# Normalised chunked gated attention with decay, then top-8 expert gating

A Trainium2 kernel in raw Bass, and a series of changes to it. Each change is traced through the code, then its result is given.

The kernel keeps the normalised input transposed as bf16 high and low parts, XTH and XTL, and works through eight groups of heads, each in sixteen chunks of 128 tokens. PE, ACT, Pool, DVE and SP each run their own program per step n: three peeled steps, a `Fori` over seven groups, and the last steps. Fourteen weight pieces per group pass through the two slots of STAGE: SP loads a piece, ACT copies its high part into WH, and Pool or DVE writes the remainder into WL. During the steps of one block, `fill` computes keys, queries, values and gates of the next block in PSUM banks, and `mm3` forms each product from three bf16 matmuls. Counting semaphores order everything, and `Sem.at` turns a group and an index into the awaited count.

## The inputs

The reference program's inputs, by name, type and shape:

~~~text
L0_attn_hidden_states: float32 [1, 2048, 512]
L0_attn_Wq: float32 [4096, 512]
L0_attn_Wk: float32 [1024, 512]
L0_attn_Wv: float32 [1024, 512]
L0_attn_Wo: float32 [512, 4096]
L0_attn_Wg: float32 [4096, 512]
L0_attn_Win: float32 [32, 512]
L0_attn_dt_bias: float32 [32]
L0_attn_A_log_bias: float32 [32]
L0_attn_gnorm_w: float32 [128]
L0_ffn_router_weight: float32 [64, 512]
L0_ffn_router_bias: float32 [64]
L0_ffn_expert_bias: float32 [64, 512]
~~~

## The kernel

This version passes the check below. Parts that the changes do not touch are left out, as marked.

~~~python
from contextlib import ExitStack
import numpy as np
import concourse.bass as bass
from concourse import mybir
F32 = mybir.dt.float32
BF16 = mybir.dt.bfloat16
ALU = mybir.AluOpType
ACT = mybir.ActivationFunctionType
AX = mybir.AxisListType
P = 128
HID = 512
KT = HID // P
H, KVH = 32, 8
G = H // KVH
L = 2048
NCH = L // P
BLK = 4
TB = BLK * P
NB = L // TB
NE = 64
TOPK = 8
EPS = 1e-5
FAR = 1.0e30
GW = G * P
NPIECE = 2 + 3 * G
PK, PQ, PV_, PG, PO = 0, 1, 1 + G, 2 + G, 2 + 2 * G
NFILL = 2 + 2 * G
PEEL = 3
FILLS = {0: {"A": 0, "B": 1, "C": 2}, 1: {"A": 3, "B": 4, "C": 5}, 2: {"A": 6, "B": 7}, 3: {"A": 8, "B": 9}}
FILL_BANK = (0, 1, 2, 1, 0, 1, 2, 0, 2, 1)
OUT_BANK = (0, 2, 1, 2)
OUT_BANK_END = {10: 1, 11: 2, 12: 0, 13: 1, 14: 0, 15: 1}
AFTER_FILL = {0: 3, 1: 2, 3: 2, 5: 2, 7: 3, 8: 2}
AFTER_FILL_PEELED = {0: 3, 1: 3, 2: 3, 3: 2, 4: 4, 5: 2, 6: 4, 7: 3}
HI = {9: (0, 1), 10: (2, 3), 11: (4, 5), 12: (6, 7), 13: (8, 9), 17: (10, 11), 18: (12, 13)}
LO_POOL = {n: HI[n][:1] for n in HI}
LO_DVE = {n: HI[n][1:] for n in HI}
LOADS = {3: (0, 1), 9: (2, 3), 10: (4, 5), 11: (6, 7), 12: (8, 9), 13: (10, 11), 17: (12, 13)}
POOL_LO = [i for n in sorted(LO_POOL) for i in LO_POOL[n]]
DVE_LO = [i for n in sorted(LO_DVE) for i in LO_DVE[n]]
def steps(last):
    return range(PEEL, NCH if last else NCH + PEEL)
def weights_at(when, n, last):
    return () if last else when.get(n if n >= PEEL else n + NCH, ())
def filled(n, last):
    return {} if last and n // BLK == NB - 1 else FILLS[n % BLK]
def use_of(b, item):
    return NFILL * b + item
def z_turn(n, last=False):
    return n + 1 + min((max(n - 1, 0) + BLK - 1) // BLK, NB - 1 if last else 2 * NB)
def k_turn(b):
    return (BLK + 1) * (b - 1) + 3 if b else 0
def fill_bank(use):
    b, item = divmod(use, NFILL)
    return FILL_BANK[item] if b else (item + 2) % 3
def out_bank(n, last):
    return OUT_BANK_END[n] if last and n in OUT_BANK_END else OUT_BANK[(n + 2) % BLK]
def cs_event(n):
    return n - (n + 1) // NCH
def in_event(n):
    return n - n // NCH - 1
def build(nc, x, cos, sin, masks, wall, rwt, rb, eb2, wint, dtb, alog, gn, out):
    rows_dram = nc.dram_tensor("rows_dram", (NCH, KVH, GW), F32).ap()
    with ExitStack() as ctx:
        def sb(name, shape, dt=F32):
            return ctx.enter_context(nc.sbuf_tensor(name, shape, dt))
        class Sem:
            def __init__(self, name, per=0, before=0, free=0):
                self.sem = ctx.enter_context(nc.semaphore(name))
                self.per, self.base, self.free = per, before + free, free
            def at(self, g, idx):
                assert self.base + idx >= 0 or (isinstance(g, int) and g * self.per + self.base + idx >= 0), "waits are above zero"
                return g * self.per + (self.base + idx + 1)
        ACC = sb("ACC", [P, NCH, HID])
        XTH = sb("XTH", [P, KT, L], BF16)
        XTL = sb("XTL", [P, KT, L], BF16)
        COS = sb("COS", [P, L])
        SIN = sb("SIN", [P, L])
        WH = sb("WH", [P, NPIECE, HID], BF16)
        WL = sb("WL", [P, NPIECE, HID], BF16)
        STAGE = sb("STAGE", [P, 2, HID])
        EG = sb("EG", [P, NCH * H])
        WJ = sb("WJ", [P, NCH * H])
        DT = sb("DT", [P, NCH * H])
        DCH = sb("DCH", [P, NCH * H])
        NG = sb("NG", [P, NCH * H])
        ROWS = sb("ROWS", [P, 2, GW])
        AFTER = sb("AFTER", [P, P])
        IDF = sb("IDF", [P, P])
        IDB = sb("IDB", [P, P], BF16)
        HALF = sb("HALF", [P, G])
        EPSC = sb("EPSC", [P, G])
        GNH = sb("GNH", [P, 1])
        RWT = sb("RWT", [P, KT, NE])
        RB = sb("RB", [P, NE])
        EBH = sb("EBH", [P, HID], BF16)
        EBL = sb("EBL", [P, HID], BF16)
        BS = sb("BS", [P, 2, BLK, 6])
        MV = sb("MV", [P, 2, BLK, 2])
        VE = sb("VE", [P, 2, BLK])
        RSTD = sb("RSTD", [P, 2, BLK])
        NMR = sb("NMR", [P, 2, BLK])
        BANK = [ctx.enter_context(nc.psum_tensor(f"B{i}", [P, 512], F32)) for i in range(8)]
        RING = (BANK[0], BANK[1], BANK[3])
        B_S, B_PV, B_IN, B_CS, B_T = BANK[2], *BANK[4:8]
        LOGITS, TURNED, MIX, DOTS = BANK[0], BANK[1], BANK[2:6], BANK[6]
        def memory(stack, tensors):
            return [stack.enter_context(nc.sbuf_tensor(name, shape, dt)) for name, shape, dt in tensors]
        with ExitStack() as over:
            MASKS, ONES, DTB, ALOG, SPD, GF, NGT = memory(over, (
                ("MASKS", [P, 3, P], F32), ("ONES", [P, P], F32), ("DTB", [P, H], F32), ("ALOG", [P, H], F32),
                ("SPD", [P, 2, 7, BLK * H], F32), ("GF", [P, NCH * H], F32), ("NGT", [P, NB, P], F32)))
        PF = sb("PF", [P, GW])
        PH = sb("PH", [P, 2, GW], BF16)
        PL = sb("PL", [P, 2, GW], BF16)
        WVF = sb("WVF", [P, G, P])
        WVH = sb("WVH", [P, GW], BF16)
        WVL = sb("WVL", [P, GW], BF16)
        YF = sb("YF", [P, GW])
        SS = sb("SS", [P, G])
        RM = sb("RM", [P, G])
        RR = sb("RR", [P, G])
        ZTH = sb("ZTH", [P, 2, GW], BF16)
        ZTL = sb("ZTL", [P, 2, GW], BF16)
        ST = sb("ST", [P, GW])
        STH = sb("STH", [P, GW], BF16)
        STL = sb("STL", [P, GW], BF16)
        with ExitStack() as over:
            (XN, XNT, LG, MX, MR, NM, EX, SUM, MK, WU, S8, RC, HRC, WS, WN, WHL, WT, WINF, WINH, WINL,
             EBF, GN) = memory(over, (
                ("XN", [P, 2, BLK, HID], F32), ("XNT", [P, BLK, HID], F32),
                ("LG", [P, BLK, NE], F32), ("MX", [P, BLK, TOPK], F32), ("MR", [P, BLK, NE], F32), ("NM", [P, BLK], F32),
                ("EX", [P, BLK, NE], F32), ("SUM", [P, BLK], F32), ("MK", [P, BLK, NE], F32), ("WU", [P, BLK, NE], F32),
                ("S8", [P, BLK], F32), ("RC", [P, BLK], F32), ("HRC", [P, BLK], F32), ("WS", [P, BLK], F32),
                ("WN", [P, BLK, NE], F32), ("WHL", [P, BLK, 2 * NE], BF16), ("WT", [P, BLK, P], BF16),
                ("WINF", [P, KT, H], F32), ("WINH", [P, KT, H], BF16), ("WINL", [P, KT, H], BF16),
                ("EBF", [P, HID], F32), ("GN", [P, 1], F32)))
        QS = sb("QS", [P, 2, TB])
        QF = sb("QF", [P, G, TB])
        QH = sb("QH", [P, 2, G, TB], BF16)
        QL = sb("QL", [P, 2, G, TB], BF16)
        KH = sb("KH", [P, 2, TB], BF16)
        KL = sb("KL", [P, 2, TB], BF16)
        KDH = sb("KDH", [P, 2, TB], BF16)
        KDL = sb("KDL", [P, 2, TB], BF16)
        VF = sb("VF", [P, 2, TB])
        VH = sb("VH", [P, 2, TB], BF16)
        VL = sb("VL", [P, 2, TB], BF16)
        G2 = sb("G2", [P, BLK + 1, GW])
        KF = sb("KF", [P, TB])
        LTF, TRIF = MASKS[:, 0, :], MASKS[:, 1, :]
# ... lines 152 to 211 left out
        block = ctx.enter_context(nc.Block())
        def wl_of(piece):
            return (wl_pool, POOL_LO.index(piece)) if piece in POOL_LO else (wl_dve, DVE_LO.index(piece))
        def mm3(out_, ah, al, bh, bl, first, last):
            nc.tensor.matmul(out_, ah, bh, start=first, stop=False)
            nc.tensor.matmul(out_, ah, bl, start=False, stop=False)
            return nc.tensor.matmul(out_, al, bh, start=False, stop=last)
# ... lines 219 to 224 left out
        def _(sp):
# ... lines 226 to 234 left out
            def load_piece(g, i, before):
                if not (isinstance(g, int) and i < 2):
                    signal, k = wl_of((i - 2) % NPIECE)
                    sp.wait_ge(signal.sem, signal.at(before if i < 2 else g, k))
                sp.dma_start(STAGE[:, i % 2, :], wall[g, i] if isinstance(g, int)
                             else wall[bass.ds(g, 1), i].rearrange("a p n -> (a p) n")).then_inc(w_landed[i % 2].sem, 16)
# ... lines 241 to 258 left out
            def step(g, n, last):
                if not (last and n >= NCH - 3):
                    load_rows(g, n + 3)
                for i in weights_at(LOADS, n, last):
                    load_piece(g + 1 if n >= PEEL else g, i, g)
            for n in range(PEEL):
                step(0, n, False)
            with sp.Fori(0, KVH - 1) as g:
# ... lines 267 to 279 left out
        def dve_stats(dve, w, f, chunks=range(BLK)):
# ... lines 281 to 286 left out
            A = chunks_of(f)
# ... lines 288 to 305 left out
        def act_normalise(act, w, f):
# ... lines 307 to 313 left out
            A = chunks_of(f)
# ... lines 315 to 317 left out
        def pe_turn(pe, f):
            for i in range(BLK):
# ... lines 320 to 324 left out
                elif f % NB:
                    pe.wait_ge(f_xnt.sem, f_xnt.at(f - 1, i))
                for k in range(KT):
                    ins = nc.tensor.transpose(MIX[i][:, k * P:(k + 1) * P], XN[:, f % 2, i, k * P:(k + 1) * P], IDF[:, :])
                ins.then_inc(f_tp.sem, 1)
# ... lines 330 to 333 left out
        def pe_logits(pe, f):
            if f:
                pe.wait_ge(f_l.sem, f_l.at(f - 1, 0))
            for i in range(BLK):
                pe.wait_ge(f_xnt.sem, f_xnt.at(f, i))
                for k in range(KT):
                    ins = nc.tensor.matmul(LOGITS[:, i * NE:(i + 1) * NE], XNT[:, i, k * P:(k + 1) * P], RWT[:, k, :],
                                           start=(k == 0), stop=(k == KT - 1))
            ins.then_inc(f_lg.sem, 1)
        def dve_gate(dve, f):
# ... lines 344 to 380 left out
        def pe_weights(pe, f):
            pe.wait_ge(f_gate.sem, f_gate.at(f, 8))
            WTP = TURNED[:, 0:256].bitcast(BF16)
# ... lines 384 to 397 left out
        def dve_scaled(dve, f):
            A = chunks_of(f)
# ... lines 400 to 403 left out
        def dve_add(dve, f):
            A = chunks_of(f)
# ... lines 406 to 415 left out
        def pool_sum(pool, f, i):
            pool.wait_ge(f_ax.sem, f_ax.at(f, i))
            A = chunks_of(f)
            nc.gpsimd.tensor_tensor(A[:, i, :], A[:, i, :], XN[:, f % 2, i, :], ALU.add).then_inc(f_acc.sem, 1)
        def pe_turn2(pe, f):
            for i in range(BLK):
                pe.wait_ge(f_xn[1].sem, f_xn[1].at(f, i))
                pe.wait_ge(f_acc.sem, f_acc.at(f, i))
                for k in range(KT):
                    ins = nc.tensor.transpose(MIX[i][:, k * P:(k + 1) * P], XN[:, f % 2, i, k * P:(k + 1) * P], IDF[:, :])
                ins.then_inc(f_tp2.sem, 1)
        def pe_dt(pe, f):
            for i in range(BLK):
                pe.wait_ge(f_xtl.sem, f_xtl.at(f, i))
                tok = f * TB + i * P
                for k in range(KT):
                    ins = mm3(DOTS[:, (f * BLK + i) * H:(f * BLK + i + 1) * H],
                              XTH[:, k, tok:tok + P], XTL[:, k, tok:tok + P], WINH[:, k, :], WINL[:, k, :],
                              k == 0, k == KT - 1)
            ins.then_inc(d_dot.sem, 1)
        def act_turned2(act, f):
            for i in range(BLK):
                act.wait_ge(f_tp2.sem, f_tp2.at(f, i))
                nc.scalar.activation(XTH[:, :, f * TB + i * P:f * TB + (i + 1) * P],
                                     MIX[i][:, :].rearrange("p (k t) -> p k t", k=KT), ACT.Copy).then_inc(f_xth.sem, 1)
        def dve_turned2(dve, f):
            for i in range(BLK):
                dve.wait_ge(f_xth.sem, f_xth.at(f, i))
                tok = f * TB + i * P
                nc.vector.tensor_tensor(XTL[:, :, tok:tok + P], MIX[i][:, :].rearrange("p (k t) -> p k t", k=KT),
                                        XTH[:, :, tok:tok + P], ALU.subtract).then_inc(f_xtl.sem, 1)
        BH = BLK * H
# ... lines 448 to 510 left out
        def _(pe):
            for signal in (cs_full, inter_full, intra_full, kt_full, zt_full, out_full):
                pe.sem_inc(signal.sem, signal.free)
            pe.wait_ge(const_dve.sem, 6)
            pe.wait_ge(const_act.sem, 2)
            pe_turn(pe, 0)
            pe_logits(pe, 0)
            for k in range(NB):
# ... lines 519 to 529 left out
                pe_dt(pe, k)
            def wkt(piece, k):
                return WH[:, piece, k * P:(k + 1) * P], WL[:, piece, k * P:(k + 1) * P]
            def bank_free(g, n, item, use):
                if n is None:
                    if use >= 3:
                        pe.wait_ge(ring_free.sem, ring_free.at(g, use - 3))
                elif n < PEEL:
                    pe.wait_ge(ring_free.sem, ring_free.at(g, use - AFTER_FILL_PEELED[item]))
                elif item in AFTER_FILL:
                    pe.wait_ge(ring_free.sem, ring_free.at(g, use - AFTER_FILL[item]))
                else:
                    pe.wait_ge(out_free.sem, out_free.at(g, n - 3))
            def fill(g, b, item, n, fresh, gw):
                use = use_of(b, item)
                out_bank = bank(use)
                bank_free(g, n, item, use)
                t0 = b % NB * TB
                if fresh:
                    piece = item if item <= PV_ else PG + KT - 1
                    pe.wait_ge(wh_ready.sem, wh_ready.at(gw, piece))
                    if item <= PV_:
                        signal, k = wl_of(piece)
                        pe.wait_ge(signal.sem, signal.at(gw, k))
                if item < PV_:
                    for k in range(KT):
                        wh, wl = wkt(item, k)
                        ins = mm3(out_bank[:, :], wh, wl, XTH[:, k, t0:t0 + TB], XTL[:, k, t0:t0 + TB], k == 0, k == KT - 1)
                elif item == PV_:
                    for s in range(BLK):
                        for k in range(KT):
                            t = t0 + s * P
                            wh, wl = wkt(item, k)
                            ins = mm3(out_bank[:, s * P:(s + 1) * P], XTH[:, k, t:t + P], XTL[:, k, t:t + P], wh, wl,
                                      k == 0, k == KT - 1)
                else:
                    t = t0 + (item - PG) * P
                    for k in range(KT):
                        if fresh and item == PG:
                            signal, i = wl_of(PG + k)
                            pe.wait_ge(signal.sem, signal.at(gw, i))
                        ins = mm3(out_bank[:, :], XTH[:, k, t:t + P], XTL[:, k, t:t + P], WH[:, PG + k, :], WL[:, PG + k, :],
                                  k == 0, k == KT - 1)
                ins.then_inc(ring_full.sem, 1)
            def turn_keys(g, b):
                if b:
                    pe.wait_ge(turn_free.sem, turn_free.at(g, k_turn(b) - 1))
                pe.wait_ge(qf_ready.sem, qf_ready.at(g, 5 * b))
                for s in range(BLK):
                    ins = nc.tensor.transpose(B_T[:, s * P:(s + 1) * P], KF[:, s * P:(s + 1) * P], IDF[:, :])
                ins.then_inc(kt_full.sem, 1)
            def scores(g, n):
                b, s = divmod(n, BLK)
                par, t = b % 2, s * P
                if s == 0:
                    pe.wait_ge(qh_ready.sem, qh_ready.at(g, 5 * b + 4))
                    pe.wait_ge(ql_ready.sem, ql_ready.at(g, 3 * b + 2))
                    pe.wait_ge(ql2_ready.sem, ql2_ready.at(g, 2 * b + 1))
                pe.wait_ge(p_ready.sem, p_ready.at(g, n - 1))
                mm3(B_S[:, :], KH[:, par, t:t + P], KL[:, par, t:t + P], QH[:, par, :, t:t + P], QL[:, par, :, t:t + P],
                        True, True).then_inc(scores_full.sem, 1)
# ... lines 591 to 601 left out
            def attend(g, n):
# ... lines 603 to 607 left out
                if s == 0:
                    pe.wait_ge(v_ready.sem, v_ready.at(g, b))
                    pe.wait_ge(ring_free.sem, ring_free.at(g, use_of(b, PV_)))
                for h in range(G):
                    c = slice(h * P, (h + 1) * P)
# ... lines 613 to 629 left out
            def project_out(g, n, last=False):
# ... lines 631 to 635 left out
                else:
                    b = step_n // BLK
                    before = {0: use_of(b + 1, PK), 1: use_of(b + 1, PQ + 1), 2: use_of(b + 1, PV_), 3: use_of(b + 1, PG + 2)}[step_n % BLK]
                    pe.wait_ge(ring_free.sem, ring_free.at(g, before))
                pe.wait_ge(zth_ready.sem, zth_ready.at(g, n))
                pe.wait_ge(turn_free.sem, turn_free.at(g, z_turn(n, last)))
                for h in range(G):
                    if n % NCH == 0:
                        pe.wait_ge(wh_ready.sem, wh_ready.at(g, n // NCH * NPIECE + PO + h))
                        signal, k = wl_of(PO + h)
                        pe.wait_ge(signal.sem, signal.at(g, n // NCH * signal.per + k))
                    c = slice(h * P, (h + 1) * P)
                    ins = mm3(into[:, :], ZTH[:, n % 2, c], ZTL[:, n % 2, c], WH[:, PO + h, :], WL[:, PO + h, :], h == 0, h == G - 1)
# ... lines 649 to 658 left out
            def step(g, n, last):
                b, s = divmod(n, BLK)
                def slot(x):
                    if x in filled(n, last):
                        fill(g, b + 1, filled(n, last)[x], n, b == NB - 1, g + 1)
                if not (last and n == NCH - 1):
                    scores(g, n + 1)
                slot("A")
                read_state(g, n)
                if n:
                    turn_z(g, n - 1, last)
                attend(g, n)
                if s == 1 and n >= 2:
                    project_out(g, n - 2, last)
                slot("B")
                slot("C")
                if s == 2 and filled(n, last):
                    turn_keys(g, b + 1)
                if s != 1 and n >= 2:
                    project_out(g, n - 2, last)
            for n in range(PEEL):
                step(0, n, False)
            with pe.Fori(0, KVH - 1) as g:
# ... lines 682 to 701 left out
        def _(act):
            for signal in (decay_ready, ph_ready, qh_ready, ss_ready, sth_ready, wvh_ready):
                act.sem_inc(signal.sem, signal.free)
            act.wait_ge(c_landed.sem, 16 * 9)
            nc.scalar.activation(EBH[:, :], EBF[:, :], ACT.Copy).then_inc(const_act.sem, 1)
# ... lines 707 to 711 left out
            def last_use(g, n, i):
                if i < PO:
                    act.wait_ge(ring_full.sem, ring_full.at(g, use_of(NB - 1, i if i <= PV_ else NFILL - 1)))
                elif n >= NCH:
                    act.wait_ge(out_full.sem, out_full.at(g, NCH - 1))
# ... lines 717 to 722 left out
            def hi(g, b, j):
                act.wait_ge(qf_ready.sem, qf_ready.at(g, 5 * b + j))
                act.wait_ge(inter_full.sem, inter_full.at(g, in_event(4 * (b - 1) - 1)))
                if j:
                    ins = nc.scalar.activation(QH[:, b % 2, j - 1, :], QF[:, j - 1, :], ACT.Copy)
                else:
                    ins = nc.scalar.activation(KH[:, b % 2, :], KF[:, :], ACT.Copy)
                ins.then_inc(qh_ready.sem, 1)
# ... lines 731 to 758 left out
            def wv_hi(g, n):
                if n % NCH == NCH - 1:
                    return
                act.wait_ge(wvf_ready.sem, wvf_ready.at(g, cs_event(n)))
                act.wait_ge(cs_full.sem, cs_full.at(g, cs_event(n - 1)))
                nc.scalar.activation(WVH[:, :], WVF[:, :, :].rearrange("p h e -> p (h e)"), ACT.Copy).then_inc(wvh_ready.sem, 1)
            def state_hi(g, n):
                if n % NCH == NCH - 1:
                    return
                act.wait_ge(st_ready.sem, st_ready.at(g, cs_event(n)))
                act.wait_ge(inter_full.sem, inter_full.at(g, in_event(n)))
                nc.scalar.activation(STH[:, :], ST[:, :], ACT.Copy).then_inc(sth_ready.sem, 1)
            def square(g, n):
                if n % NCH:
                    act.wait_ge(y_ready.sem, y_ready.at(g, in_event(n)))
                else:
                    act.wait_ge(intra_full.sem, intra_full.at(g, n))
                act.wait_ge(rm_ready.sem, rm_ready.at(g, n - 1))
                for h in range(G):
                    ins = nc.scalar.activation(YF[:, h * P:(h + 1) * P], B_PV[:, h * P:(h + 1) * P], ACT.Square,
                                               scale=float(P) ** -0.5, accum_out=SS[:, h:h + 1])
                ins.then_inc(ss_ready.sem, 1)
# ... lines 781 to 806 left out
            for item in range(NFILL):
                use = use_of(0, item)
                if item < PV_:
                    swap(0, 0, item, use)
                if 0 < item <= PV_:
                    hi(0, 0, item - 1)
                if item in (0, 4):
                    act_sums(act, NB - 2 + item // 4)
                if item in (1, 5):
                    act_rows(act, NB - 2 + item // 4)
                if item == PV_:
                    values(0, 0, use)
                elif item > PV_:
                    gate(0, 0, item - PG, use)
            keys_hi(0, 0)
            decay(0, 0)
# ... lines 823 to 825 left out
            def step(g, n, last):
                b, s = divmod(n, BLK)
                now = filled(n, last)
                back = filled(n - 1, last) if n else {}
                nxt = not (last and n == NCH - 1)
                def slot(x):
                    item = now[x]
                    if item < PV_:
                        swap(g, b + 1, item, use_of(b + 1, item))
                    elif item == PV_:
                        values(g, b + 1, use_of(b + 1, item))
                    else:
                        gate(g, b + 1, item - PG, use_of(b + 1, item))
                def next_weights():
                    for i in weights_at(HI, n, last):
                        if n >= PEEL:
                            last_use(g, n, i)
                        split_hi(g + 1 if n >= PEEL else g, i)
                if nxt:
                    p_hi(g, n + 1)
                if s == 1 and now:
                    hi(g, b + 1, back["B"])
                if now:
                    slot("A")
                if s == 2 and now:
                    hi(g, b + 1, back["B"])
                if n:
                    zt_hi(g, n - 1)
                if s == 1 and now:
                    hi(g, b + 1, back["C"])
                if nxt:
                    wv_hi(g, n + 1)
                if n == 0:
                    act.wait_ge(d_sent.sem, 16 * NB)
                if n % NCH == 2:
                    next_weights()
                square(g, n)
                state_hi(g, n)
                if n % NCH != 2:
                    next_weights()
                if s >= 2 and now:
                    slot("B")
                if s == 0 and now:
                    slot("B")
                    hi(g, b + 1, now["A"])
                if not (last and n >= NCH - 2):
                    decay(g, n + 2)
                if s == 0 and now:
                    slot("C")
                if s == 1 and now:
                    slot("B")
                    hi(g, b + 1, now["A"])
                if s == 1 and now:
                    slot("C")
                if s == 2 and now:
                    keys_hi(g, b + 1)
            for n in range(PEEL):
                step(0, n, False)
            with act.Fori(0, KVH - 1) as g:
                for n in steps(False):
                    step(g, n, False)
            for n in steps(True):
                step(KVH - 1, n, True)
            act_normalise(act, 0, NB)
            zt_hi(KVH - 1, NCH - 1)
            act_turned(act, NB)
            act_normalise(act, 0, NB + 1)
            for f in range(NB, 2 * NB):
                act_exp(act, f)
                if NB + 1 < f + 1 < 2 * NB:
                    act_normalise(act, 0, f + 1)
                if f + 1 < 2 * NB:
                    act_turned(act, f + 1)
                act_weights(act, f)
        @block.gpsimd
        def _(pool):
            for signal in (pl_ready, ql_ready, wvf_ready, wvl_ready, rm_ready):
                pool.sem_inc(signal.sem, signal.free)
            nc.gpsimd.memset(HALF[:, :], -0.5).then_inc(const_pool.sem, 1)
            nc.gpsimd.memset(EPSC[:, :], EPS).then_inc(const_pool.sem, 1)
            pool.wait_ge(const_pool.sem, 2)
            def split_lo(g, i):
                pool.wait_ge(wh_ready.sem, wh_ready.at(g, i))
                nc.gpsimd.tensor_tensor(WL[:, i, :], STAGE[:, i % 2, :], WH[:, i, :], ALU.subtract).then_inc(wl_of(i)[0].sem, 1)
            def times_sin(g, b, j):
                sl = (j + 1) % 2
                pool.wait_ge(swap_ready.sem, swap_ready.at(g, 5 * b + j))
                t0 = b % NB * TB
                nc.gpsimd.tensor_tensor(QS[:, sl, :], QS[:, sl, :], SIN[:, t0:t0 + TB], ALU.mult).then_inc(sin_ready.sem, 1)
            def lo(g, b, j):
                pool.wait_ge(qh_ready.sem, qh_ready.at(g, 5 * b + j))
                if j:
                    ins = nc.gpsimd.tensor_tensor(QL[:, b % 2, j - 1, :], QF[:, j - 1, :], QH[:, b % 2, j - 1, :], ALU.subtract)
                else:
                    ins = nc.gpsimd.tensor_tensor(KL[:, b % 2, :], KF[:, :], KH[:, b % 2, :], ALU.subtract)
                ins.then_inc(ql_ready.sem, 1)
            def mask_rows(g, n):
                pool.wait_ge(rows_landed[n % 2].sem, g * (NCH // 2 * 16) + (n // 2 + 1) * 16)
                rows = ROWS[:, n % 2, :].rearrange("p (h i) -> p h i", h=G)
                nc.gpsimd.tensor_tensor(rows, rows, AFTER[:, None, :].broadcast_to([P, G, P]), ALU.add).then_inc(rows_masked.sem, 1)
            def weighted_v(g, n):
                if n % NCH == NCH - 1:
                    return
                b, s = divmod(n, BLK)
                pool.wait_ge(wvh_ready.sem, wvh_ready.at(g, cs_event(n - 1)))
                pool.wait_ge(wvl_ready.sem, wvl_ready.at(g, cs_event(n - 1)))
                if s == 0:
                    pool.wait_ge(v_ready.sem, v_ready.at(g, b))
                nc.gpsimd.tensor_tensor(WVF[:, :, :], VF[:, b % 2, None, s * P:(s + 1) * P].broadcast_to([P, G, P]),
                                            tab(WJ, g, n)[:, :, None].broadcast_to([P, G, P]), ALU.mult).then_inc(wvf_ready.sem, 1)
            def wv_lo(g, n):
                if n % NCH == NCH - 1:
                    return
                pool.wait_ge(wvh_ready.sem, wvh_ready.at(g, cs_event(n)))
                pool.wait_ge(cs_full.sem, cs_full.at(g, cs_event(n - 1)))
                nc.gpsimd.tensor_tensor(WVL[:, :], WVF[:, :, :].rearrange("p h e -> p (h e)"), WVH[:, :], ALU.subtract).then_inc(wvl_ready.sem, 1)
            def p_lo(g, n):
                pool.wait_ge(ph_ready.sem, ph_ready.at(g, n))
                nc.gpsimd.tensor_tensor(PL[:, n % 2, :], PF[:, :], PH[:, n % 2, :], ALU.subtract).then_inc(pl_ready.sem, 1)
            def inv_rms(g, n):
                pool.wait_ge(ss_ready.sem, ss_ready.at(g, n))
                nc.gpsimd.tensor_tensor(RM[:, :], SS[:, :], EPSC[:, :], ALU.add).then_inc(rm_ready.sem, 1)
                pool.wait_ge(rm_ready.sem, rm_ready.at(g, n))
                pool.wait_ge(z_ready.sem, z_ready.at(g, n - 1))
                nc.gpsimd.tensor_tensor(RR[:, :], RM[:, :], HALF[:, :], ALU.pow).then_inc(rr_ready.sem, 1)
            pool_rstd(pool, 0, 0)
            pool_rstd(pool, 0, 1)
            for k in range(NB):
                if k >= 2:
                    pool_wj(pool, k - 2)
                for i in range(max(3 * k - 2, 0), 3 * k + 1):
                    split_lo(0, i)
                pool_rstd(pool, 1, k)
                if k + 2 < NB:
                    pool_rstd(pool, 0, k + 2)
            pool.wait_ge(rope_landed.sem, 32)
            for item in range(PV_):
                times_sin(0, 0, item)
                if item in (0, 4):
                    pool_wj(pool, NB - 2 + item // 4)
                if item in (1, 4):
                    lo(0, 0, item - 1)
            lo(0, 0, PV_ - 1)
            pool.wait_ge(d_wj.sem, d_wj.at(NB - 1, 0))
            pool.wait_ge(after_ready.sem, 1)
            mask_rows(0, 0)
            mask_rows(0, 1)
            p_lo(0, 0)
            weighted_v(0, 0)
            wv_lo(0, 0)
            def step(g, n, last):
                b, s = divmod(n, BLK)
                now = filled(n, last)
                nxt = not (last and n == NCH - 1)
                def sine(x):
                    times_sin(g, b + 1, now[x])
                def next_lo():
                    for i in weights_at(LO_POOL, n, last):
                        split_lo(g + 1 if n >= PEEL else g, i)
                if nxt:
                    p_lo(g, n + 1)
                    weighted_v(g, n + 1)
                if s == 1 and now:
                    lo(g, b + 1, FILLS[0]["A"])
                if s == 2 and now:
                    lo(g, b + 1, FILLS[1]["A"])
                    lo(g, b + 1, FILLS[1]["B"])
                if s < 2 and now:
                    sine("A")
                if n % NCH == 2:
                    next_lo()
                if not (last and n >= NCH - 2):
                    mask_rows(g, n + 2)
                inv_rms(g, n)
                if s == 0 and now:
                    sine("B")
                if nxt:
                    wv_lo(g, n + 1)
                if s == 1 and now:
                    sine("B")
                if s == 0 and now:
                    sine("C")
                if n % NCH != 2:
                    next_lo()
            for n in range(PEEL):
                step(0, n, False)
            with pool.Fori(0, KVH - 1) as g:
                for n in steps(False):
                    step(g, n, False)
            for n in steps(True):
                step(KVH - 1, n, True)
            pool_rstd(pool, 0, NB)
            pool_rstd(pool, 0, NB + 1)
            for f in range(NB, 2 * NB):
                if f + 2 < 2 * NB:
                    pool_rstd(pool, 0, f + 2)
                for i in range(BLK if f + 1 < 2 * NB else 0):
                    pool_sum(pool, f, i)
        @block.vector
        def _(dve):
            for signal in (ql2_ready, p_ready, qf_ready, out_free, z_ready, inter_read, st_ready, stl_ready):
                dve.sem_inc(signal.sem, signal.free)
            dve_stats(dve, 0, 0)
            dve.wait_ge(c_landed.sem, 16 * 9)
# ... lines 1030 to 1054 left out
            def times_cos(g, b, j, use):
                t0 = b % NB * TB
                dve.wait_ge(swap_ready.sem, swap_ready.at(g, 5 * b + j))
                dve.wait_ge(qh_ready.sem, qh_ready.at(g, 5 * (b - 1) + j))
                if j in (1, 2):
                    dve.wait_ge(ql2_ready.sem, ql2_ready.at(g, 2 * (b - 1) + j - 1))
                else:
                    dve.wait_ge(ql_ready.sem, ql_ready.at(g, 3 * (b - 1) + max(j - 2, 0)))
                if j == 0:
                    dve.wait_ge(kt_full.sem, kt_full.at(g, b - 1))
                nc.vector.tensor_tensor(rotated(j), bank(use)[:, :], COS[:, t0:t0 + TB], ALU.mult).then_inc(ring_free.sem, 1)
            def add_sin(g, b, j, use):
                dve.wait_ge(ring_free.sem, ring_free.at(g, use))
                dve.wait_ge(sin_ready.sem, sin_ready.at(g, 5 * b + j))
                nc.vector.tensor_tensor(rotated(j), rotated(j), QS[:, (j + 1) % 2, :], ALU.add).then_inc(qf_ready.sem, 1)
            def q_lo(g, b, j):
                dve.wait_ge(qh_ready.sem, qh_ready.at(g, 5 * b + j))
                nc.vector.tensor_tensor(QL[:, b % 2, j - 1, :], QF[:, j - 1, :], QH[:, b % 2, j - 1, :],
                                        ALU.subtract).then_inc(ql2_ready.sem, 1)
# ... lines 1074 to 1077 left out
            def silu2(g, b, s, use):
                dve.wait_ge(tanh_ready.sem, tanh_ready.at(g, 4 * b + s))
                slot = G2[:, s + b % 2 * (s == BLK - 1), :]
                nc.vector.scalar_tensor_tensor(slot, slot, 1.0, bank(use)[:, :], ALU.add, ALU.mult).then_inc(ring_free.sem, 1)
# ... lines 1082 to 1106 left out
            def update_state(g, n):
                if n % NCH == NCH - 1:
                    return
                dve.wait_ge(cs_full.sem, cs_full.at(g, cs_event(n)))
                dve.wait_ge(sth_ready.sem, sth_ready.at(g, cs_event(n - 1)))
                dve.wait_ge(stl_ready.sem, stl_ready.at(g, cs_event(n - 1)))
                if n % NCH == 0:
                    nc.vector.tensor_copy(ST[:, :], B_CS[:, :]).then_inc(st_ready.sem, 1)
                    return
                dc = tab(DCH, g, n)
                for h in range(G):
                    c = slice(h * P, (h + 1) * P)
                    ins = nc.vector.scalar_tensor_tensor(ST[:, c], ST[:, c], dc[:, h:h + 1], B_CS[:, c], ALU.mult, ALU.add)
                ins.then_inc(st_ready.sem, 1)
            def state_lo(g, n):
                if n % NCH == NCH - 1:
                    return
                dve.wait_ge(sth_ready.sem, sth_ready.at(g, cs_event(n)))
                dve.wait_ge(inter_full.sem, inter_full.at(g, in_event(n)))
                nc.vector.tensor_tensor(STL[:, :], ST[:, :], STH[:, :], ALU.subtract).then_inc(stl_ready.sem, 1)
            def gated(g, n):
# ... lines 1128 to 1137 left out
                ins.then_inc(z_ready.sem, 1)
            def w_lo(g, i):
                dve.wait_ge(wh_ready.sem, wh_ready.at(g, i))
                nc.vector.tensor_tensor(WL[:, i, :], STAGE[:, i % 2, :], WH[:, i, :], ALU.subtract).then_inc(wl_dve.sem, 1)
            def zt_lo(g, n):
                dve.wait_ge(zth_ready.sem, zth_ready.at(g, n))
                dve.wait_ge(out_full.sem, out_full.at(g, n - 2))
                nc.vector.scalar_tensor_tensor(ZTL[:, n % 2, :], B_T[:, :], GNH[:, 0:1], ZTH[:, n % 2, :], ALU.mult, ALU.subtract).then_inc(turn_free.sem, 1)
            def add_out(g, n, last=False):
                dve.wait_ge(out_full.sem, out_full.at(g, n))
                nc.vector.tensor_tensor(ACC[:, n % NCH, :], ACC[:, n % NCH, :], RING[out_bank(n, last)][:, :], ALU.add).then_inc(out_free.sem, 1)
            for item in range(NFILL):
                use = use_of(0, item)
                if item - 2 in (1, 2):
                    q_lo(0, 0, item - 2)
                if item < PV_:
                    times_cos(0, 0, item, use)
                if 0 < item <= PV_:
                    add_sin(0, 0, item - 1, use - 1)
                if item == PV_:
                    v_lo(0, 0, use)
                elif item > PV_:
                    silu2(0, 0, item - PG, use)
            keys_lo(0, 0)
            dve.wait_ge(d_wj.sem, d_wj.at(NB - 1, 0))
            decayed(0, 0)
            def step(g, n, last):
                b, s = divmod(n, BLK)
                now = filled(n, last)
                nxt = not (last and n == NCH - 1)
                def use(item):
                    return use_of(b + 1, item)
                def slot(x):
                    if now[x] < PV_:
                        times_cos(g, b + 1, now[x], use(now[x]))
                    else:
                        silu2(g, b + 1, now[x] - PG, use(now[x]))
                def next_lo():
                    for i in weights_at(LO_DVE, n, last):
                        w_lo(g + 1 if n >= PEEL else g, i)
                def add(item):
                    add_sin(g, b + 1, item, use(item))
                if nxt:
                    decayed(g, n + 1)
                if s == 1 and now:
                    add(FILLS[0]["C"])
                if s == 2 and now:
                    v_lo(g, b + 1, use(PV_))
                    add(FILLS[1]["B"])
                if s != 2 and n >= PEEL:
                    add_out(g, n - 3, last)
                if s == 1 and now:
                    q_lo(g, b + 1, FILLS[0]["B"])
                if s == 3 and now:
                    keys_lo(g, b + 1)
                scale_inter(g, n)
                if now:
                    slot("A")
                combine(g, n)
                update_state(g, n)
                if n:
                    zt_lo(g, n - 1)
                if n % NCH == 2:
                    next_lo()
                if s < 2 and now:
                    add(now["A"])
                state_lo(g, n)
                if last and n >= NCH - BLK:
                    dve_stats(dve, 0, NB, (n - NCH + BLK,))
                gated(g, n)
                if s == 1 and n >= PEEL:
                    add_out(g, n - 2, last)
                if s == 1 and now:
                    q_lo(g, b + 1, FILLS[0]["C"])
                if now:
                    slot("B")
                if s == 0 and now:
                    add(now["B"])
                    slot("C")
                if n % NCH != 2:
                    next_lo()
            for n in range(PEEL):
                step(0, n, False)
            with dve.Fori(0, KVH - 1) as g:
                for n in steps(False):
                    step(g, n, False)
            for n in steps(True):
                step(KVH - 1, n, True)
            add_out(KVH - 1, NCH - 3, True)
            zt_lo(KVH - 1, NCH - 1)
            add_out(KVH - 1, NCH - 2, True)
            dve_stats(dve, 0, NB + 1)
            add_out(KVH - 1, NCH - 1, True)
            for f in range(NB, 2 * NB):
                dve_gate(dve, f)
                if f + 2 < 2 * NB:
                    dve_stats(dve, 0, f + 2)
                if f + 1 < 2 * NB:
                    dve_mixed(dve, f)
            dve_scaled(dve, 2 * NB - 1)
            dve.wait_ge(f_acc.sem, f_acc.at(2 * NB - 2, 3))
# ... lines 1239 to 1248 left out
def kernel(**inputs):
# ... lines 1250 to 1252 left out
    def by_tile(w):
        return w.reshape(w.shape[0], KT, P).transpose(2, 1, 0)
    cos, sin, masks = constants()
    wall = np.empty((KVH, NPIECE, P, HID), a["Wq"].dtype)
    for g in range(KVH):
        wall[g, PK] = by_tile(a["Wk"][g * P:(g + 1) * P]).reshape(P, HID)
        wall[g, PV_] = by_tile(a["Wv"][g * P:(g + 1) * P]).reshape(P, HID)
        for h in range(G):
            c = slice((g * G + h) * P, (g * G + h + 1) * P)
            wall[g, PQ + h] = by_tile(a["Wq"][c]).reshape(P, HID)
            wall[g, PO + h] = a["Wo"][:, c].T
        wall[g, PG:PG + KT] = by_tile(a["Wg"][g * GW:(g + 1) * GW]).transpose(1, 0, 2)
    rep = lambda v: np.broadcast_to(v[None, :], (P, v.shape[0]))
    xs = a["hidden_states"].reshape(NB, BLK, P, HID).transpose(0, 2, 1, 3)
# ... lines 1267 to 1273 left out
    aps = [nc.dram_tensor(k, v.shape, mybir.dt.from_np(v.dtype), kind="ExternalInput").ap() for k, v in arrays.items()]
    o = nc.dram_tensor("out", (NB, P, BLK, HID), F32, kind="ExternalOutput").ap()
# ... lines 1276 to 1279 left out
~~~

## The check

Each version is built for the chip and then run in the instruction-level simulator with its race detector on. The run must end, and the outputs must be finite and agree with the reference within bounds. A version can fail by a data race (a PSUM bank conflict among them), a semaphore race, a deadlock, NaN or inf, wrong values, a read of memory that it has not written, or a refusal by the build. The simulator fills memory that was never written with NaN and refuses most reads of bytes that still belong to an earlier tile.

## Change 1, to the kernel above

~~~diff
--- before.py
+++ after.py
@@ -32,10 +32,10 @@
 OUT_BANK_END = {10: 1, 11: 2, 12: 0, 13: 1, 14: 0, 15: 1}
 AFTER_FILL = {0: 3, 1: 2, 3: 2, 5: 2, 7: 3, 8: 2}
 AFTER_FILL_PEELED = {0: 3, 1: 3, 2: 3, 3: 2, 4: 4, 5: 2, 6: 4, 7: 3}
-HI = {9: (0, 1), 10: (2, 3), 11: (4, 5), 12: (6, 7), 13: (8, 9), 17: (10, 11), 18: (12, 13)}
-LO_POOL = {n: HI[n][:1] for n in HI}
-LO_DVE = {n: HI[n][1:] for n in HI}
-LOADS = {3: (0, 1), 9: (2, 3), 10: (4, 5), 11: (6, 7), 12: (8, 9), 13: (10, 11), 17: (12, 13)}
+HI = {9: (0,), 10: (1, 2), 11: (3, 4, 5), 12: (6, 7, 8), 13: (9,), 17: (10, 11), 18: (12, 13)}
+LO_POOL = {9: (0,), 10: (1,), 11: (3, 5), 12: (6, 7), 13: (9,), 17: (10,), 18: (12,)}
+LO_DVE = {10: (2,), 11: (4,), 12: (8,), 17: (11,), 18: (13,)}
+LOADS = {3: (0, 1), 9: (2,), 10: (3, 4), 11: (5, 6, 7), 12: (8, 9), 13: (10, 11), 18: (12, 13)}
 POOL_LO = [i for n in sorted(LO_POOL) for i in LO_POOL[n]]
 DVE_LO = [i for n in sorted(LO_DVE) for i in LO_DVE[n]]
 def steps(last):
@@ -117,6 +117,7 @@
         WVH = sb("WVH", [P, GW], BF16)
         WVL = sb("WVL", [P, GW], BF16)
         YF = sb("YF", [P, GW])
+        SQ = sb("SQ", [P, P])
         SS = sb("SS", [P, G])
         RM = sb("RM", [P, G])
         RR = sb("RR", [P, G])
@@ -548,8 +549,8 @@
                 if fresh:
                     piece = item if item <= PV_ else PG + KT - 1
                     pe.wait_ge(wh_ready.sem, wh_ready.at(gw, piece))
-                    if item <= PV_:
-                        signal, k = wl_of(piece)
+                    for i in range(PG, PG + KT) if item == PG else (piece,):
+                        signal, k = wl_of(i)
                         pe.wait_ge(signal.sem, signal.at(gw, k))
                 if item < PV_:
                     for k in range(KT):
@@ -565,9 +566,6 @@
                 else:
                     t = t0 + (item - PG) * P
                     for k in range(KT):
-                        if fresh and item == PG:
-                            signal, i = wl_of(PG + k)
-                            pe.wait_ge(signal.sem, signal.at(gw, i))
                         ins = mm3(out_bank[:, :], XTH[:, k, t:t + P], XTL[:, k, t:t + P], WH[:, PG + k, :], WL[:, PG + k, :],
                                   k == 0, k == KT - 1)
                 ins.then_inc(ring_full.sem, 1)
@@ -857,12 +855,8 @@
                     wv_hi(g, n + 1)
                 if n == 0:
                     act.wait_ge(d_sent.sem, 16 * NB)
-                if n % NCH == 2:
-                    next_weights()
                 square(g, n)
                 state_hi(g, n)
-                if n % NCH != 2:
-                    next_weights()
                 if s >= 2 and now:
                     slot("B")
                 if s == 0 and now:
@@ -875,6 +869,7 @@
                 if s == 1 and now:
                     slot("B")
                     hi(g, b + 1, now["A"])
+                next_weights()
                 if s == 1 and now:
                     slot("C")
                 if s == 2 and now:
@@ -979,9 +974,6 @@
                 nxt = not (last and n == NCH - 1)
                 def sine(x):
                     times_sin(g, b + 1, now[x])
-                def next_lo():
-                    for i in weights_at(LO_POOL, n, last):
-                        split_lo(g + 1 if n >= PEEL else g, i)
                 if nxt:
                     p_lo(g, n + 1)
                     weighted_v(g, n + 1)
@@ -989,11 +981,8 @@
                     lo(g, b + 1, FILLS[0]["A"])
                 if s == 2 and now:
                     lo(g, b + 1, FILLS[1]["A"])
-                    lo(g, b + 1, FILLS[1]["B"])
                 if s < 2 and now:
                     sine("A")
-                if n % NCH == 2:
-                    next_lo()
                 if not (last and n >= NCH - 2):
                     mask_rows(g, n + 2)
                 inv_rms(g, n)
@@ -1001,12 +990,14 @@
                     sine("B")
                 if nxt:
                     wv_lo(g, n + 1)
+                if s == 2 and now:
+                    lo(g, b + 1, FILLS[1]["B"])
                 if s == 1 and now:
                     sine("B")
+                for i in weights_at(LO_POOL, n, last):
+                    split_lo(g + 1 if n >= PEEL else g, i)
                 if s == 0 and now:
                     sine("C")
-                if n % NCH != 2:
-                    next_lo()
             for n in range(PEEL):
                 step(0, n, False)
             with pool.Fori(0, KVH - 1) as g:
@@ -1172,9 +1163,6 @@
                         times_cos(g, b + 1, now[x], use(now[x]))
                     else:
                         silu2(g, b + 1, now[x] - PG, use(now[x]))
-                def next_lo():
-                    for i in weights_at(LO_DVE, n, last):
-                        w_lo(g + 1 if n >= PEEL else g, i)
                 def add(item):
                     add_sin(g, b + 1, item, use(item))
                 if nxt:
@@ -1197,8 +1185,6 @@
                 update_state(g, n)
                 if n:
                     zt_lo(g, n - 1)
-                if n % NCH == 2:
-                    next_lo()
                 if s < 2 and now:
                     add(now["A"])
                 state_lo(g, n)
@@ -1209,13 +1195,13 @@
                     add_out(g, n - 2, last)
                 if s == 1 and now:
                     q_lo(g, b + 1, FILLS[0]["C"])
+                for i in weights_at(LO_DVE, n, last):
+                    w_lo(g + 1 if n >= PEEL else g, i)
                 if now:
                     slot("B")
                 if s == 0 and now:
                     add(now["B"])
                     slot("C")
-                if n % NCH != 2:
-                    next_lo()
             for n in range(PEEL):
                 step(0, n, False)
             with dve.Fori(0, KVH - 1) as g:
~~~

The change redistributes the weight pieces over the steps in HI, LO_POOL, LO_DVE and LOADS, moves the splits within ACT, Pool and DVE steps, gathers fill's gate waits, and adds an unused SQ. Two things are to be checked: whether every piece passes through the two STAGE slots without a cycle of waits among the engines, and whether fill's waits order all WL writes before PE's reads.

`load_piece` fills slot `i % 2` after waiting on `wl_of((i - 2) % NPIECE)`, a count raised by the subtract that itself waited for ACT's copy; both readers of the slot are then done. Two steps carry three pieces over two slots. At n = 11 ACT splits 3 and 4, Pool's `split_lo` of 3 lets SP load 5, and ACT splits 5. At n = 12 pieces 6, 7 and 8 go likewise.

ACT reaches `next_weights` without later work of the others: `mask_rows` stands before `split_lo`, and the bank for slot "C" at n = 12 comes from `add_out` of chunk 9, ahead of `w_lo`. In the other split steps the bank for slot "B" likewise comes from an `add_out` ahead of `w_lo` or from the step before. Pool reaches `split_lo` on `p_hi`, `wv_hi`, `square` and, where s < 2, the `swap` of slot "B", all earlier on ACT. No circle closes.

In `fill`, items 0 to 5 wait for their own piece. Item 6 waits for pieces 6, 7 and 9 at positions 4, 5 and 6 of POOL_LO and for 8 at position 2 of DVE_LO, before its first matmul. Items 7 to 9 follow it, and `project_out` waits for 10 to 13.

Verdict: it passes the check.

Result: the version passed the check.

## Change 2, on top of change 1

~~~diff
--- before.py
+++ after.py
@@ -117,7 +117,6 @@
         WVH = sb("WVH", [P, GW], BF16)
         WVL = sb("WVL", [P, GW], BF16)
         YF = sb("YF", [P, GW])
-        SQ = sb("SQ", [P, P])
         SS = sb("SS", [P, G])
         RM = sb("RM", [P, G])
         RR = sb("RR", [P, G])
@@ -549,8 +548,8 @@
                 if fresh:
                     piece = item if item <= PV_ else PG + KT - 1
                     pe.wait_ge(wh_ready.sem, wh_ready.at(gw, piece))
-                    for i in range(PG, PG + KT) if item == PG else (piece,):
-                        signal, k = wl_of(i)
+                    if item <= PV_:
+                        signal, k = wl_of(piece)
                         pe.wait_ge(signal.sem, signal.at(gw, k))
                 if item < PV_:
                     for k in range(KT):
@@ -974,6 +973,9 @@
                 nxt = not (last and n == NCH - 1)
                 def sine(x):
                     times_sin(g, b + 1, now[x])
+                def next_lo():
+                    for i in weights_at(LO_POOL, n, last):
+                        split_lo(g + 1 if n >= PEEL else g, i)
                 if nxt:
                     p_lo(g, n + 1)
                     weighted_v(g, n + 1)
@@ -981,8 +983,11 @@
                     lo(g, b + 1, FILLS[0]["A"])
                 if s == 2 and now:
                     lo(g, b + 1, FILLS[1]["A"])
+                    lo(g, b + 1, FILLS[1]["B"])
                 if s < 2 and now:
                     sine("A")
+                if n % NCH == 2:
+                    next_lo()
                 if not (last and n >= NCH - 2):
                     mask_rows(g, n + 2)
                 inv_rms(g, n)
@@ -990,14 +995,12 @@
                     sine("B")
                 if nxt:
                     wv_lo(g, n + 1)
-                if s == 2 and now:
-                    lo(g, b + 1, FILLS[1]["B"])
                 if s == 1 and now:
                     sine("B")
-                for i in weights_at(LO_POOL, n, last):
-                    split_lo(g + 1 if n >= PEEL else g, i)
                 if s == 0 and now:
                     sine("C")
+                if n % NCH != 2:
+                    next_lo()
             for n in range(PEEL):
                 step(0, n, False)
             with pool.Fori(0, KVH - 1) as g:
~~~

The change removes SQ, limits fill's WL wait to items up to PV_, and moves Pool's lo and split_lo calls, placing next_lo before mask_rows where n % NCH is 2. Two things are to be checked: whether PE's gate matmuls are ordered after the WL writes of pieces PG to PG + KT - 1, and whether Pool's next_lo can finish before mask_rows given ACT's order of decay and next_weights.

`fill` now reaches `wl_of` only under `if item <= PV_`, pieces 0 to 5, and the matmul loop holds no wait. Gate item 6 still waits for `wh_ready.at(gw, piece)` with piece 9, but ACT raises that before Pool subtracts piece 9, so `fill` does not order its read of WL after that write. In the steps, the first fresh gate fill is at n = 14. This is a second fault, met later than the one below.

At n = 2 the test `n % NCH == 2` sends Pool into `next_lo` before `mask_rows(g, n + 2)`. By then wh_ready stands at 12: ten pieces from the prologue, and 10 and 11 from n = 1. `split_lo(0, 12)` needs a thirteenth.

ACT would add it in `next_weights`, which stands after `decay(g, n + 2)`. `decay(0, 4)` takes the rows that `mask_rows(0, 4)` completes, the fifth increment of rows_masked; Pool has made four, for chunks 0 to 3. Pool waits for ACT's piece 12, ACT waits for Pool's fifth mask, and neither can move: a deadlock.

Verdict: it deadlocks.

Result: the version deadlocked.

~~~text
DeadlockException: Deadlock detected!
simulate(): machine quiescent with 14 timeline(s) still parked — deadlock:
  Core 0: PL waits for ACT, ACT waits for PL.
  The program has branches, so an instruction said to be still to come may never run.
  Core 0: PL is stuck at I-7332 (TensorTensor, kernel.py:903): wh_ready (Sem140) is 12 and must be >= 13. ACT I-5353 (Activation, kernel.py:708) would add 1, but comes 5 instructions after I-5347, where ACT is stuck; 15 more instructions would add to it.
  Core 0: ACT is stuck at I-5347 (EventSemaphore, just before 
~~~

## Change 3, to the kernel above

~~~diff
--- before.py
+++ after.py
@@ -548,8 +548,8 @@
                 if fresh:
                     piece = item if item <= PV_ else PG + KT - 1
                     pe.wait_ge(wh_ready.sem, wh_ready.at(gw, piece))
-                    if item <= PV_:
-                        signal, k = wl_of(piece)
+                    for i in range(PG, PG + KT) if item == PG else (piece,):
+                        signal, k = wl_of(i)
                         pe.wait_ge(signal.sem, signal.at(gw, k))
                 if item < PV_:
                     for k in range(KT):
@@ -565,9 +565,6 @@
                 else:
                     t = t0 + (item - PG) * P
                     for k in range(KT):
-                        if fresh and item == PG:
-                            signal, i = wl_of(PG + k)
-                            pe.wait_ge(signal.sem, signal.at(gw, i))
                         ins = mm3(out_bank[:, :], XTH[:, k, t:t + P], XTL[:, k, t:t + P], WH[:, PG + k, :], WL[:, PG + k, :],
                                   k == 0, k == KT - 1)
                 ins.then_inc(ring_full.sem, 1)
~~~

The change moves the waits for the WL gate pieces from fill's matmul loop to before it, and makes later fresh gate items wait for the last gate piece. Two things are to be checked: whether all four pieces from PG are awaited with the right wl_pool and wl_dve counts before WL is read, and whether those splits can complete without needing the ring_full that this fill has yet to signal.

POOL_LO is 0, 2, 4, 6, 8, 10, 12 and DVE_LO holds the odd pieces. For item 6 the loop runs over `range(PG, PG + KT)`, pieces 6 to 9: it waits for wl_pool at positions 3 and 4 (pieces 6 and 8) and for wl_dve at positions 3 and 4 (pieces 7 and 9). All four waits stand before the first `mm3`, so every read of `WL[:, PG + k, :]` follows its write. Items 7 to 9 have piece 9, and its count was already awaited by item 6. Items up to PV_ wait for their own piece as printed.

The single `ins.then_inc(ring_full.sem, 1)` stands after the loop over k. In the kernel above, the wait for piece 9 in the last pass already preceded that increment, so ring_full of item 6 depended on all four splits. The matmuls of the first three passes signal nothing, and starting them later withholds nothing from another engine.

The splits do not ask for this fill either: `last_use` for pieces 6 to 9 awaits `use_of(NB - 1, NFILL - 1)`, use 39 at n = 11, while the fresh item 6 is use 46 at n = 14.

Verdict: it passes the check.

Result: the version passed the check.
